# A change to a kernel

A Trainium2 kernel in raw Bass. Each change is traced through the code before it is run; then its result is given, and at the end why.

## The inputs

From the reference program:

~~~python
kernel_name = 'mk_decoder_preln_d1_seqx_r8_d09ab9'
~~~

The reference program's inputs, by name, type and shape:

~~~text
x: float32 [32, 64, 256]
ctx_512: float32 [32, 64, 64]
L0_attn_ln_q_g: float32 [256]
L0_attn_ln_q_b: float32 [256]
L0_attn_Wq: float32 [256, 256]
L0_attn_bq: float32 [256]
L0_attn_ln_kv_g: float32 [256]
L0_attn_ln_kv_b: float32 [256]
L0_attn_Wkv: float32 [256, 512]
L0_attn_bkv: float32 [512]
L0_attn_ln_h_g: float32 [16]
L0_attn_ln_h_b: float32 [16]
L0_attn_Wo: float32 [256, 256]
L0_attn_bo: float32 [256]
L0_xattn_Wq: float32 [2048, 256]
L0_xattn_w_kc_q: float32 [16, 128, 192]
L0_xattn_w_kc_kv: float32 [16, 128, 64]
L0_xattn_W_qr: float32 [16, 192, 64]
L0_xattn_W_kr: float32 [16, 64, 64]
L0_xattn_Wo: float32 [256, 2048]
L0_ffn_Wr: float32 [256, 8]
L0_ffn_Wg: float32 [8, 256, 256]
L0_ffn_Wu: float32 [8, 256, 256]
L0_ffn_Wd: float32 [8, 256, 256]
~~~

## The kernel

This version passes the check below. Parts that the changes do not touch are left out, as marked.

~~~python
from contextlib import ExitStack
import numpy as np
import concourse.bass as bass
from concourse import mybir
F32 = mybir.dt.float32
F32R = mybir.dt.float32r
I32 = mybir.dt.int32
U32 = mybir.dt.uint32
ALU = mybir.AluOpType
ACT = mybir.ActivationFunctionType
AX = mybir.AxisListType.X
EPS = 1e-5
B, S, D = 32, 64, 256
P = 128
NT = B * S // P
KD = D // P
# ... lines 17 to 20 left out
HQ = XQ // 2
E, F = 8, 256
KF = F // P
WE = 2 * KD * F + KF * D
PARTS_OF = ((0, 3), (3, 4))
CAP = [4 * P * (hi - lo) for lo, hi in PARTS_OF]
TILES = [2 * c // P + E - 1 for c in CAP]
FIRST = [0, TILES[0]]
ROWS = [-(-(E * c + (E - 1) * P) // 512) * 512 for c in CAP]
def constants():
    p = np.arange(P)
    c = {}
    c["ident"] = np.eye(P)
    c["ones"] = np.ones((P, P))
    c["half"] = np.stack([p < 64, p >= 64], 1)
    c["parity"] = np.stack([p // HD % 2 == 0, p // HD % 2 == 1], 1)
    c["parity32"] = np.stack([p // 32 % 2 == 0, p // 32 % 2 == 1], 1)
    f = (np.float32(8000.0 / 200.0) ** np.linspace(0.0, 1.0, HD // 2, dtype=np.float32)) * np.float32(200.0) / np.float32(1000.0)
    f = (np.float32(200.0) * f / np.float32(1000.0)).astype(np.float32)
    ang = ((p % S).astype(np.float32)[:, None] * f[None, :]).astype(np.float32).astype(np.float64)
    c["rotc"], c["rots"] = np.cos(ang), np.sin(ang)
    def angles(pos, dim):
        inv = (np.float32(1.0) / np.float32(10000.0) ** (np.arange(0, dim, 2, dtype=np.float32) / np.float32(dim))).astype(np.float32)
        return (pos.astype(np.float32)[:, None] * inv[None, :]).astype(np.float32).astype(np.float64)
    a = np.repeat(angles(p % S, XC), 2, axis=1)
    c["kvc"] = np.cos(a)
    c["kvs"] = np.sin(a) * np.where(np.arange(XC) < XC // 2, -1.0, 1.0)
    a = np.repeat(angles(np.arange(S), XQ), 2, axis=1)
    t = np.zeros((P, 3, 4, S))
    for j in range(3):
        i = (p % 64, 64 * (1 - p // 32 % 2) + p % 32, 32 + p % 64)[j]
        t[:, j, 0], t[:, j, 1] = np.cos(a[:, i]).T, np.sin(a[:, i]).T
        t[:, j, 2], t[:, j, 3] = np.cos(a[:, HQ + i]).T, np.sin(a[:, HQ + i]).T
    c["xrope"] = t.reshape(P, -1)
    i = np.arange(E)
    c["before"] = np.tile((i[None, :] < i[:, None]).astype(np.float64).reshape(1, -1), (P, 1))
    c["tri"] = (p[:, None] < p[None, :]).astype(np.float64)
    c["ebase"] = np.tile(np.concatenate([i * cap for cap in CAP])[None, :], (P, 1))
# ... lines 59 to 64 stand in the diff
    def __init__(self, engine):
        self.engine, self.passed = engine, {}
    def wait_ge(self, sem, n):
        if n > self.passed.get(sem.name, 0):
            self.engine.wait_ge(sem, n)
            self.passed[sem.name] = n
class Space:
    def __init__(self, nc, start):
        self.nc, self.at = nc, start
    def __call__(self, name, shape, dt=F32):
        t = self.nc.alloc_sbuf_tensor_at(name, shape, dt, offset=self.at)
        self.at += (4 * int(np.prod(shape[1:])) + 31) // 32 * 32
# ... lines 77 to 108 left out
def in_front(kind, name, c):
    return sum(when(kind, q) < when(name, c) for q in instances(kind))
def decoder(nc, a, const_dram, const_at, out):
    with ExitStack() as ctx:
        ctx.enter_context(nc.allow_non_contiguous_dma(reason="small parameter vectors"))
        sem = lambda name: ctx.enter_context(nc.semaphore(name))
        banks = ctx.enter_context(nc.psum_tensor("bank", [P, 8 * 512], F32))
        bank = [banks[:, 512 * i:512 * i + 512] for i in range(8)]
        keep = Space(nc, 16512)
        x = keep("x", [P, NT * D])
        cst = keep("cst", [P, const_at["_"]])
        C = lambda name: cst[:, const_at[name][0]:const_at[name][1]]
        stat = keep("stat", [P, 4, 6])
        mv = keep("mv", [P, 4, 2])
        rstd = keep("rstd", [P, 4])
        small = keep("small", [P, 4])
        nmax = [keep(f"nmax{i}", [P, 8]) for i in range(4)]
        csum = [keep(f"csum{i}", [P, 8]) for i in range(2)]
        inv = [keep(f"inv{i}", [P, 8]) for i in range(2)]
        ssb = [keep(f"ssb{i}", [P, 512]) for i in range(2)]
        ex = [keep(f"ex{i}", [P, 512]) for i in range(4)]
        split_at = keep.at
        xhat = keep("xhat", [P, 4, D])
        xth = keep("xth", [P, KD, 512], F32R)
        xtl = keep("xtl", [P, KD, 512], F32R)
        assert split_at + 4 * 2 * WE <= keep.at
        ident = C("ident")
        s1 = Space(nc, keep.at)
# ... lines 137 to 153 left out
        stats = s1("stats", [P, NT, 6])
        mvs = s1("mvs", [P, NT, 2])
        vars_e = s1("vars_e", [P, NT])
        tops = s1("tops", [P, 2, NT])
        rstds = s1("rstds", [P, 2, NT])
        hscale = s1("hscale", [P, NT])
# ... lines 160 to 172 left out
        w2 = Space(nc, keep.at)
        wbh = w2("wbh", [P, KD, 2, XH * HQ], F32R)
        wbl = w2("wbl", [P, KD, 2, XH * HQ], F32R)
        assert w2.at <= kept_at
        m0 = [w2(f"m0_{n}", [P, 512]) for n in range(4)]
# ... lines 178 to 184 stand in the diff
        emax = s4("emax", [P, 4])
        esum = s4("esum", [P, 4])
# ... lines 187 to 193 stand in the diff
        pick = [s4(f"pick{i}", [P, 4, E]) for i in range(2)]
        slot = s4("slot", [P, 4, E])
        slotf = s4("slotf", [P, 4, 2])
        index = s4("index", [P, NT, 2], U32)
        share = s4("share", [P, NT, 2])
        mstat = s4("mstat", [P, 4, 6])
# ... lines 200 to 216 stand in the diff
        wop = a2("wop", [P, NP, D])
        s2 = Space(nc, a2.at)
        qc = a2("qc", [P, NP, 512])
        after_scores = a2.at
        a2("first_expert", [P, WE])
        ctxs = a2("ctxs", [P, 8, XC])
        kvt = a2("kvt", [P, 8, XC])
        a2("second_expert", [P, WE - 2 * 8 * XC])
# ... lines 225 to 234 left out
        wkv_s = s2("wkv_s", [P, XH, XC])
        woT = s2("woT", [P, 2, 4, D])
        whi = Space(nc, split_at)("whi", [P, E * WE], F32R)
        low = Space(nc, after_scores)
# ... lines 239 to 245 stand in the diff
        gu = [s6(f"gu{i}", [P, F]) for i in range(2)]
        thh = [s6(f"thh{i}", [P, KF, P], F32R) for i in range(2)]
        thl = [s6(f"thl{i}", [P, KF, P], F32R) for i in range(2)]
# ... lines 249 to 263 stand in the diff
            sem("bwide_made"), sem("w1_split"), sem("kcol_made"), sem("bias_rows"), sem("crow_made"), sem("crow_split"))
        s_w1h, s_crh = sem("w1_high"), sem("crow_high")
        s_cvps, s_cvT, s_obps, s_borow = sem("value_bias_T"), sem("cvT_made"), sem("out_bias"), sem("borow_made")
        s_stat, s_mv, s_var, s_top, s_rstd, s_xhat = (
            sem("stat"), sem("mv"), sem("var"), sem("top"), sem("rstd"), sem("xhat"))
        s_xhatT, s_xth, s_xtl, s_hscale = sem("xhatT"), sem("xth"), sem("xtl"), sem("hscale_rows")
        s_qk, s_qkb, s_p01, s_p23, s_rot = sem("qk"), sem("qkb"), sem("p01"), sem("p23"), sem("rot")
        s_hsum, s_cent, s_sq, s_proj, s_val, s_hss, s_hvar = (
            sem("hsum"), sem("centred"), sem("sq"), sem("proj"), sem("values"), sem("hss"), sem("hvar"))
        s_newt, s_yn2, s_yn, s_ynT, s_keys = sem("newton"), sem("hscale"), sem("yn"), sem("ynT"), sem("keys")
        s_S, s_nmax, s_ex, s_exT, s_exs, s_av = (
            sem("S"), sem("nmax"), sem("ex"), sem("exT"), sem("exs"), sem("av"))
        s_rden, s_an, s_xb, s_anT, s_aT, s_po, s_resid = (
            sem("rden"), sem("an"), sem("xb"), sem("anT"), sem("aT"), sem("attn_out"), sem("resid"))
        s_kTp, s_kT, s_fps, s_fh, s_fold = (
            sem("keysT_ps"), sem("keysT"), sem("fold_ps"), sem("fold_high"), sem("fold_low"))
        s_oTp, s_oT, s_wpp, s_wp, s_wkp, s_wk = (
            sem("outsT_ps"), sem("outsT"), sem("out_fold_ps"), sem("out_fold"), sem("key_fold_ps"), sem("key_fold"))
        c_kvc, c_kvt, c_kvr, c_kvTp, c_kvT, c_rm0, c_ctx0 = (
            sem("kv_c"), sem("kvt"), sem("kvr"), sem("kvT_ps"), sem("kvT"), sem("rope_first"), sem("context_part"))
        c_proj, c_rm, c_ropeG, c_ropeV, c_lat, c_qb = (
            sem("c_proj"), sem("c_rm"), sem("c_ropeG"), sem("c_ropeV"), sem("c_lat"), sem("c_qb"))
        c_sum, c_inv, c_exn, c_ctxv, c_cn, c_co, c_xc = (
            sem("c_sum"), sem("c_inv"), sem("c_exn"), sem("c_ctxv"), sem("c_norm"), sem("c_out"), sem("c_x"))
        w_hi, w_lo = sem("w_high"), sem("w_low")
        r_route, r_rstd, r_xhat, r_xT, r_xTs, r_log, r_exp, r_pos, r_table = (
# ... lines 290 to 298 stand in the diff
        def load_run(e, table, run, most):
# ... lines 300 to 306 stand in the diff
        RANK_PARTS = 4
        COMBINE_AT = TILES[0] + 6
        def mm(e, o, l, r, start, stop):
            return e.matmul(o, l, r, start=start, stop=stop, skip_group_check=True)
# ... lines 311 to 321 left out
        ln_tiles = lambda g: slice((0, 2, 8)[g], (2, 8, NT)[g])
        ln_group = lambda c: 0 if c == 0 else 1 if c < 4 else 2
        cols = lambda c, t: slice(256 * (c % 2) + t * P, 256 * (c % 2) + (t + 1) * P)
        wide = lambda v: v[:, :].rearrange("p (h o) -> p h o", o=1).broadcast_to([P, 64, HD])
        qk_pair = qkb[:, :, :].rearrange("p t (h f two) -> p (t h) f two", f=8, two=2)
        qk_even, qk_odd = qk_pair[:, :, :, 0], qk_pair[:, :, :, 1]
        rot_c = C("rotc").rearrange("p (o f) -> p o f", o=1).broadcast_to([P, 64, 8])
        rot_s = C("rots").rearrange("p (o f) -> p o f", o=1).broadcast_to([P, 64, 8])
# ... lines 330 to 336 left out
        pos_bank = lambda b: bank[1] if b < 3 else bank[7]
# ... lines 338 to 353 left out
        per_head = lambda v: v[:, :].rearrange("p (n o) -> p n o", o=1).broadcast_to([P, 8, 64])
# ... lines 355 to 362 left out
        def on_v(n):
            return sum(q <= n for q in ON_V)
# ... lines 365 to 374 left out
        def tensor(e):
# ... lines 376 to 396 left out
            def half_products(blk, n):
                g, j = divmod(n, 3)
                lo = 4 * HQ * g + P * j
# ... lines 400 to 526 left out
            def keys_fold(n):
                w.wait_ge(s_kT, 10)
                bank2_free("wk", n)
                for g8 in range(8):
# ... lines 531 to 536 left out
                    else:
                        for h in range(4):
                            lo = HQ * h + 64 * (1 - h % 2)
# ... lines 540 to 610 left out
            def latents(blk, g):
# ... lines 612 to 620 left out
                for n, (j, half) in enumerate(rounds):
                    for tile_n in ((1,) if j else (0, 2)):
                        wait_rope(w, blk, 3 * g + tile_n)
                    for r in range(2):
                        for c in range(2):
                            rows = slice(64 * r, 64 * r + 64)
# ... lines 627 to 637 left out
            def cross_scores(blk, b):
# ... lines 639 to 642 left out
                for n2 in range(4):
                    if n2 == 3 or b:
                        w.wait_ge(c_qb, 8 * (blk + 1))
                    for odd in range(2):
                        rows = slice(64 * odd, 64 * odd + 64)
# ... lines 648 to 658 left out
            def contexts(blk, b, parts=(0, 1)):
# ... lines 660 to 662 left out
                w.wait_ge(r_route, RK * (blk - 1) + 5 if blk else 0)
                if b > 2:
                    w.wait_ge(c_rm, 12 * (blk + 1) + AHEAD if blk < 3 else 48)
                    w.wait_ge(r_route, RK * blk)
                if parts == (1,):
                    w.wait_ge(c_ctx0, 3 * blk + b + 1)
                for part in parts:
                    for odd in range(2):
                        rows, at = slice(64 * odd, 64 * odd + 64), 64 * (odd ^ part)
# ... lines 672 to 693 left out
            def route_T(b):
# ... lines 695 to 698 left out
                w.wait_ge(r_route, RK * b)
# ... lines 700 to 709 left out
            def route_pos(b):
                w.wait_ge(r_route, RK * b + 17)
# ... lines 712 to 762 left out
            def x_T(i):
                w.wait_ge(d_xs[i % 4], 16 * (i // 4 + 1))
                w.wait_ge(c_xc, 13)
                w.wait_ge(t_xl, i)
                transposes(e, [(bank[0][:, k * P:(k + 1) * P], xs[i % 4][:, k * P:(k + 1) * P]) for k in range(KD)]).then_inc(t_xT, 1)
            def gate_up(i, at):
                w.wait_ge(t_xl, i + 1)
                w.wait_ge(t_gu, i - 1)
# ... lines 771 to 775 left out
                last.then_inc(t_proj, 1)
            def h_T(i):
                w.wait_ge(t_gu, i + 1)
                w.wait_ge(t_hl, i)
                w.wait_ge(c_xc, 16)
                transposes(e, [(bank[3][:, k * P:(k + 1) * P], gu[i % 2][:, k * P:(k + 1) * P]) for k in range(KF)]).then_inc(t_hT, 1)
            def down(i, at):
                w.wait_ge(t_hl, i + 1)
                w.wait_ge(t_y, i - 1)
# ... lines 785 to 787 left out
                last.then_inc(t_down, 1)
            tiles = sum(TILES)
# ... lines 790 to 794 left out
            for i in range(tiles + 2):
                if i < tiles:
                    w.wait_ge(r_table, part_of(i) + 1)
# ... lines 798 to 808 left out
        def vector(e):
            w = Waits(e)
            def norm_stats(g):
# ... lines 812 to 826 left out
                e.tensor_scalar(vars_e[:, at], var, EPS, None, ALU.add).then_inc(s_var, 1)
# ... lines 828 to 840 left out
            def normed_low(c):
# ... lines 842 to 845 left out
                e.tensor_tensor(xtl[:, :, at], two_halves(bank[0]), xth[:, :, at].bitcast(F32), ALU.subtract).then_inc(s_xtl, 1)
            def rotate(c):
# ... lines 848 to 857 left out
                e.tensor_tensor(yr_pair[c % 2][:, :, :, 1], pv[2], pv[3], ALU.add).then_inc(s_rot, 1)
            def head_sums(c):
                w.wait_ge(s_rot, c + 1)
                w.wait_ge(s_cent, c)
                e.tensor_reduce(hsum[:, :], yr_head[c % 2], AX, ALU.add).then_inc(s_hsum, 1)
            def head_centred(c):
                w.wait_ge(s_hsum, c + 1)
                e.scalar_tensor_tensor(yr_head[c % 2], wide(hsum), -1.0 / HD, yr_head[c % 2], ALU.mult, ALU.add).then_inc(s_cent, 1)
            def head_squares(c):
                w.wait_ge(s_sq, c + 1)
                w.wait_ge(s_yn, c)
                e.tensor_reduce(hvar[:, :], sq[:, :, :].rearrange("p t (h d) -> p (t h) d", d=HD), AX, ALU.add).then_inc(s_hss, 1)
# ... lines 870 to 874 left out
                e.tensor_scalar(newton[:, :].bitcast(I32), hvar[:, :].bitcast(I32), 1, None, ALU.logical_shift_right).then_inc(s_newt, 1)
                e.tensor_scalar(half_v[:, :], hvar[:, :], -0.5, None, ALU.mult)
                w.wait_ge(s_newt, 11 * c + 1)
                e.tensor_scalar(hstd[:, :].bitcast(I32), newton[:, :].bitcast(I32), -1.0, float(0x5f3759df), ALU.mult, ALU.add).then_inc(s_newt, 1)
            def head_root(c):
                for n in range(3):
# ... lines 881 to 885 left out
                    e.scalar_tensor_tensor(hstd[:, :], newton[:, :], 1.5, hstd[:, :], ALU.add, ALU.mult).then_inc(s_newt, 1)
# ... lines 887 to 912 left out
            def residual(c):
                w.wait_ge(s_po, c + 1)
                w.wait_ge(s_xb, c + 1)
                e.tensor_tensor(tile(2 * c, 2), bank[2][:, :], tile(2 * c, 2), ALU.add).then_inc(s_resid, 1)
            def weights():
# ... lines 918 to 924 left out
                done = 0
                for k in range(KD):
                    for n, lo, hi in ((0, 0, D), (2, D, 3 * D)):
                        e.tensor_scalar(w1h[:, k, lo:hi], w1[:, k, lo:hi], lncol[:, n, k:k + 1], None, ALU.mult).then_inc(s_w1h, 1)
                        done += 1
                        w.wait_ge(s_w1h, done)
# ... lines 931 to 933 left out
            def bias_rows():
# ... lines 935 to 937 left out
                e.tensor_tensor(crow[:, D:3 * D], bank[5][:, :], brow[:, D:3 * D], ALU.add).then_inc(s_crow, 1)
# ... lines 939 to 942 left out
                e.tensor_copy(onesr[:, :], C("ones")).then_inc(s_csplit, 1)
# ... lines 944 to 948 left out
            def out_bias():
                w.wait_ge(s_obps, 1)
                e.tensor_tensor(borow[:, :], bank[7][:, 0:D], brow[:, 3 * D:4 * D], ALU.add).then_inc(s_borow, 1)
            def queries_fold(hp, k):
# ... lines 953 to 955 left out
                e.tensor_tensor(at(wbl), src, at(wbh).bitcast(F32), ALU.subtract).then_inc(s_fold, 1)
            def first_norm_stats():
# ... lines 958 to 966 left out
                e.tensor_scalar(small[:, 0:4], mv[:, 0:4, 1], EPS, None, ALU.add).then_inc(s_top, 1)
# ... lines 968 to 973 left out
            def first_normed_low(c):
# ... lines 975 to 977 left out
                e.tensor_tensor(xtl[:, :, half_cols(c)], two_halves(bank[0]), xth[:, :, half_cols(c)].bitcast(F32), ALU.subtract).then_inc(s_xtl, 1)
            def rope_products(blk, n):
# ... lines 980 to 991 left out
                if n in ON_V:
                    w.wait_ge(c_rm, 12 * blk + n + 1)
                    w.wait_ge(c_lat, 8 * blk + 2 * (g - 2) + 2)
                    for half, (first, second, op) in enumerate(((0, 1, ALU.subtract), (2, 3, ALU.add))):
# ... lines 996 to 1041 left out
            per_tile = lambda v: v[:, :].rearrange("p (t o) -> p t o", o=1).broadcast_to([P, 4, E])
            in_tiles = lambda v, n: v.rearrange("p (o n) -> p o n", o=1).broadcast_to([v.shape[0], n, v.shape[1]])
            def route_stats(b):
# ... lines 1045 to 1049 left out
                w.wait_ge(r_route, RK * b + 1)
                for t in range(4):
                    last = e.bn_aggr(mmv[:, t, :], mstat[:, t, :])
                last.then_inc(r_route, 1)
                w.wait_ge(r_route, RK * b + 2)
                e.tensor_scalar(mvar[:, :], mmv[:, :, 1], EPS, None, ALU.add).then_inc(r_route, 1)
            def route_norm(b):
                w.wait_ge(r_rstd, b + 1)
# ... lines 1058 to 1064 stand in the diff
                w.wait_ge(r_log, b + 1)
                e.tensor_reduce(emax[:, :], l3, AX, ALU.max).then_inc(r_route, 1)
                w.wait_ge(r_route, RK * b + 4)
                e.tensor_tensor(ew[:, :, :], l3, per_tile(emax), ALU.subtract).then_inc(r_route, 1)
            def rank_compare(b):
                mine = ew[:, :, :].rearrange("p t (i o) -> p t i o", o=1).broadcast_to([P, 4, E, E])
                other = ew[:, :, :].rearrange("p t (o j) -> p t o j", o=1).broadcast_to([P, 4, E, E])
                lower = C("before").rearrange("p (o i j) -> p o i j", o=1, j=E).broadcast_to([P, 4, E, E])
                at = RK * b
                w.wait_ge(r_exp, b + 1)
                e.tensor_tensor(cmpa[:, :, :, :], other, mine, ALU.is_gt)
                e.tensor_tensor(cmpb[:, :, :, :], other, mine, ALU.is_equal).then_inc(r_route, 1)
                w.wait_ge(r_route, at + 6)
                e.tensor_tensor(cmpb[:, :, :, :], cmpb[:, :, :, :], lower, ALU.mult).then_inc(r_route, 1)
            def rank_sum(b):
                at = RK * b
                w.wait_ge(r_route, at + 7)
                e.tensor_tensor(cmpa[:, :, :, :], cmpa[:, :, :, :], cmpb[:, :, :, :], ALU.add).then_inc(r_route, 1)
                w.wait_ge(r_route, at + 8)
                e.tensor_reduce(rank[:, :, :], cmpa[:, :, :, :], AX, ALU.add).then_inc(r_route, 1)
            def rank_chosen(b):
                at = RK * b
# ... lines 1087 to 1094 left out
                e.tensor_tensor(before[:, 1, :], before[:, 0, :], chosen[:, 0, :], ALU.add)
                e.tensor_reduce(esum[:, :], ew[:, :, :], AX, ALU.add).then_inc(r_route, 1)
                w.wait_ge(r_route, at + 11)
                e.tensor_tensor(before[:, 2, :], before[:, 1, :], chosen[:, 1, :], ALU.add)
                e.reciprocal(esum[:, :], esum[:, :]).then_inc(r_route, 1)
                w.wait_ge(r_route, at + 12)
                e.tensor_tensor(before[:, 3, :], before[:, 2, :], chosen[:, 2, :], ALU.add)
                e.tensor_tensor(ew[:, :, :], ew[:, :, :], per_tile(esum), ALU.mult).then_inc(r_route, 1)
            def rank_shares(b):
                at = RK * b
                w.wait_ge(r_route, at + 13)
                e.tensor_tensor(before[:, 4, :], before[:, 3, :], chosen[:, 3, :], ALU.add)
                for k in range(2):
                    e.scalar_tensor_tensor(pick[k][:, :, :], rank[:, :, :], float(k), ew[:, :, :], ALU.is_equal, ALU.mult).then_inc(r_route, 1)
                for k in range(2):
                    w.wait_ge(r_route, at + 14 + k)
                    e.tensor_reduce(share[:, 4 * b:4 * b + 4, k], pick[k][:, :, :], AX, ALU.add).then_inc(r_route, 1)
            def route_slots(b):
                at = RK * b
                pos = pos_bank(b)[:, 32:64].rearrange("p (t n) -> p t n", n=E)
                base = C("ebase")[:, E * (b == 3):E * (b == 3) + E]
                w.wait_ge(r_pos, b + 1)
                e.tensor_tensor(slot[:, :, :], pos, in_tiles(base, 4), ALU.add).then_inc(r_route, 1)
                w.wait_ge(r_route, at + 18)
                for k in range(2):
                    e.scalar_tensor_tensor(pick[k][:, :, :], rank[:, :, :], float(k), slot[:, :, :], ALU.is_equal, ALU.mult).then_inc(r_route, 1)
                for k in range(2):
# ... lines 1122 to 1132 stand in the diff
            def table_ends(q):
                n, cap, at = TILES[q], CAP[q], 10 * q
                w.wait_ge(r_route, RK * PARTS_OF[q][1])
# ... lines 1136 to 1159 stand in the diff
                if n == at["stats"]:
                    route_stats(b)
                elif n == at["norm"]:
                    route_norm(b)
# ... lines 1164 to 1178 left out
                elif n == at["slots"]:
# ... lines 1180 to 1186 left out
            def norm_stats(blk):
# ... lines 1188 to 1197 left out
                e.tensor_scalar(small[:, 0:4], mv[:, 0:4, 1], EPS, None, ALU.add).then_inc(s_top, 1)
            def norm_vectors(blk):
# ... lines 1200 to 1202 left out
                for t in range(4):
                    last = e.tensor_scalar(xhat[:, t, :], tile(4 * nxt + t), mv[:, t, 0:1], rstd[:, t:t + 1], ALU.subtract, ALU.mult)
# ... lines 1205 to 1210 left out
            def cross_sum(blk, b):
                i = 8 * blk + b
                w.wait_ge(s_ex, 32 + i + 1)
                if blk == 3 and b < 5:
                    w.wait_ge(c_inv, i - 1)
                    e.tensor_reduce(csum[b % 2][:, :], segments(ex[b % 4]), AX, ALU.add).then_inc(c_sum, 1)
# ... lines 1217 to 1219 left out
            def context_out(blk, b):
                i = 8 * blk + b
                w.wait_ge(c_ctxv, i + 1)
                if b > 2:
                    for part in range(2):
                        last = e.tensor_copy(qc[:, 4 * part:4 * part + 4, b * 64:(b + 1) * 64],
                                             context_banks(b)[part][:, 256 * part:256 * part + 256].rearrange("p (n s) -> p n s", s=S))
# ... lines 1227 to 1229 left out
            def norm_T(blk, k):
                w.wait_ge(s_xth, 10 + 2 * blk + k + 1)
                e.tensor_tensor(xtls[(blk + 1) % 2][:, k, :], bank[6][:, :], xths[(blk + 1) % 2][:, k, :].bitcast(F32), ALU.subtract).then_inc(s_xtl, 1)
            def cross_out(blk, t):
                w.wait_ge(c_co, 4 * blk + t + 1)
                e.tensor_tensor(tile(4 * blk + t), out_bank(blk, t)[:, 0:D], tile(4 * blk + t), ALU.add).then_inc(c_xc, 1)
            def weights_low(n):
                at = slice(WE * n, WE * (n + 1))
                w.wait_ge(w_hi, n + 1)
                e.tensor_tensor(wlo[:, at], wraw[:, at], whi[:, at].bitcast(F32), ALU.subtract).then_inc(w_lo, 1)
# ... lines 1240 to 1273 left out
                        table(0)
                    if blk == 3 and 8 <= s < 12:
                        weights_low(s - 6)
            def x_low(i):
# ... lines 1278 to 1283 stand in the diff
                e.tensor_tensor(gu[i % 2][:, :], bank[1 + i % 2][:, F:2 * F], sg[i % 2][:, :], ALU.mult).then_inc(t_gu, 1)
            def h_low(i):
                w.wait_ge(t_hh, i + 1)
                e.tensor_tensor(thl[i % 2][:, :, :], bank[3][:, 0:256].rearrange("p (k n) -> p k n", k=KF), thh[i % 2][:, :, :].bitcast(F32),
# ... lines 1288 to 1297 stand in the diff
            weights_low(7)
            cross_out(3, 3)
            x_low(1)
            for i in range(tiles + 2):
                if i < tiles:
                    gated(i)
                if 1 <= i <= tiles:
# ... lines 1305 to 1310 stand in the diff
                    table_ends(1)
                if i == ROUTE_LAST["slots"] + 2:
                    table_rows(1)
                if i >= COMBINE_AT:
                    combine(i - COMBINE_AT)
            for t in range(tiles + 2 - COMBINE_AT, NT):
                combine(t)
            e.drain().then_inc(s_phase, 1)
        def scalar(e):
            w = Waits(e)
            e.dma_start(cst[:, :], const_dram).then_inc(d_cst, 16)
            for n, s in enumerate(["L0_attn_ln_q_g", "L0_attn_ln_q_b", "L0_attn_ln_kv_g", "L0_attn_ln_kv_b"]):
                e.dma_start(lncol[:, n, :], a[s].rearrange("(k p) -> p k", p=P)).then_inc(d_ln, 16)
            for s, lo, hi in (("L0_attn_bq", 0, D), ("L0_attn_bkv", D, 3 * D), ("L0_attn_bo", 3 * D, 4 * D)):
                e.dma_start(brow[:, lo:hi], a[s].rearrange("(o n) -> o n", o=1).broadcast_to([P, hi - lo])).then_inc(d_brow, 16)
# ... lines 1326 to 1491 left out
            def route_step(b, n, at=ROUTE_AT):
# ... lines 1493 to 1498 left out
                elif n == at["exp"]:
                    w.wait_ge(r_route, RK * b + 5)
# ... lines 1501 to 1521 left out
            def x_high(i):
                w.wait_ge(t_xT, i + 1)
                w.wait_ge(t_proj, i - 2)
                e.activation(txh[i % 3][:, :, :], bank[0][:, 0:256].rearrange("p (k n) -> p k n", k=KD), ACT.Copy).then_inc(t_xh, 1)
            def silu(i):
                w.wait_ge(t_proj, i + 1)
                w.wait_ge(t_gu, i - 1)
                e.activation(sg[i % 2][:, :], bank[1 + i % 2][:, 0:F], ACT.Silu).then_inc(t_silu, 1)
            def h_high(i):
                w.wait_ge(t_hT, i + 1)
                w.wait_ge(t_down, i - 1)
                e.activation(thh[i % 2][:, :, :], bank[3][:, 0:256].rearrange("p (k n) -> p k n", k=KF), ACT.Copy).then_inc(t_hh, 1)
            def copy_out(i):
                w.wait_ge(t_down, i + 1)
                w.wait_ge(d_ys[i % 4], 16 * (i // 4))
                e.activation(ys[i % 4][:, :], bank[4 + i % 2][:, 0:D], ACT.Copy).then_inc(t_y, 1)
            tiles = sum(TILES)
# ... lines 1539 to 1542 left out
            for i in range(tiles + 2):
# ... lines 1544 to 1549 left out
                if i + 2 < tiles:
                    x_high(i + 2)
                route_step(3, i, ROUTE_LAST)
            e.drain().then_inc(s_phase, 1)
        def gpsimd(e):
# ... lines 1555 to 1559 left out
            for t in vbd:
                e.tensor_copy(t[:, :, :].rearrange("p b (n w) -> p (b n) w", w=VW)[:, :, 2 * HD:VW],
                              C("half").rearrange("p (o w) -> p o w", o=1).broadcast_to([P, 4 * NP, 2])).then_inc(s_ones, 1)
            def norm_roots(g):
                at = ln_tiles(g)
                w.wait_ge(s_top, g + 1)
                e.tensor_tensor(rstds[:, :, at], tops[:, :, at], C("power").rearrange("p (n t) -> p n t", t=NT)[:, :, at], ALU.pow).then_inc(s_rstd, 1)
            def add_bias(c):
# ... lines 1568 to 1570 left out
                e.tensor_tensor(two, two, borow[:, :].rearrange("p (o d) -> p o d", o=1).broadcast_to([P, 2, D]), ALU.add).then_inc(s_xb, 1)
            def first_norm_root():
                w.wait_ge(s_top, 4)
                e.tensor_tensor(rstd[:, 0:4], small[:, 0:4], C("power")[:, 0:4], ALU.pow).then_inc(s_rstd, 1)
# ... lines 1575 to 1581 left out
            spread_over = lambda name, lo, hi: C(name)[:, lo:hi].rearrange("p (o d) -> p o d", o=1).broadcast_to([P, 8, hi - lo])
            def context(blk):
# ... lines 1584 to 1593 left out
                e.tensor_tensor(kvr[:, :, :], kvr[:, :, :], kvt[:, :, :], ALU.add).then_inc(c_kvr, 1)
            def rope_sums(blk, n):
# ... lines 1596 to 1600 left out
                for half, (first, second, op) in enumerate(((0, 1, ALU.subtract), (2, 3, ALU.add))):
                    last = e.tensor_tensor(rope[n % 6][half][:, :], m4[n % 2][first][:, :], m4[n % 2][second][:, :], op)
                last.then_inc(c_ropeG, 1)
            def route_step(b, n, at=ROUTE_AT):
                if n == at["stats"]:
                    w.wait_ge(r_route, RK * b + 3)
                    w.wait_ge(r_xhat, b)
                    e.tensor_tensor(mrstd[:, :], mvar[:, :], C("power")[:, 0:4], ALU.pow).then_inc(r_rstd, 1)
# ... lines 1609 to 1615 stand in the diff
            def cross_normed(blk, b):
                i = 8 * blk + b
                w.wait_ge(c_inv, i + 1)
                e.tensor_tensor(segments(ex[b % 4]), segments(ex[b % 4]), per_head(inv[b % 2]), ALU.mult).then_inc(c_exn, 1)
            SCATTER_AT = [{7: (0,), 8: (1,), 9: (2, 3), 10: (4, 5), 11: (6, 7)}] * 3 + [{3: (0,), 4: (1,), 5: (2, 3), 6: (4,), 7: (5, 6), 8: (7,)}]
            for blk in range(4):
                for n in rope_tiles(blk):
# ... lines 1623 to 1625 left out
                    if n == 7 and blk < 3:
                        w.wait_ge(s_top, 4 + blk + 1)
                        w.wait_ge(s_xhat, 9 + blk)
                        e.tensor_tensor(rstd[:, 0:4], small[:, 0:4], C("power")[:, 0:4], ALU.pow).then_inc(s_rstd, 1)
                    if blk:
                        route_step(blk - 1, n)
                for s in range(13):
                    if 1 <= s < 9:
                        cross_normed(blk, s - 1)
                    if s < AHEAD and blk < 3:
                        rope_sums(blk + 1, s)
                    if blk and s in SCATTER_AT[blk]:
                        for n in SCATTER_AT[blk][s]:
# ... lines 1639 to 1662 stand in the diff
            xv = a["x"].rearrange("b s d -> (b s) d").rearrange("(t p) d -> p t d", p=P)
            e.dma_start(x3[:, 0:2, :], xv[:, 0:2, :]).then_inc(d_x0, 16)
            e.dma_start(w1[:, :, 0:D], a["L0_attn_Wq"].rearrange("(k p) n -> p k n", p=P)).then_inc(d_w1, 16)
            e.dma_start(w1[:, :, D:3 * D], a["L0_attn_Wkv"].rearrange("(k p) n -> p k n", p=P)).then_inc(d_w1, 16)
# ... lines 1667 to 1671 left out
            for n, s in enumerate(["L0_attn_ln_h_g", "L0_attn_ln_h_b"]):
                for r in range(8):
                    e.dma_start(hcol[r * HD:(r + 1) * HD, n:n + 1], a[s].rearrange("(d o) -> d o", o=1)).then_inc(d_hcol, 16)
            for t in range(2):
                e.dma_start(wqr_s[:, :, t, :], a["L0_xattn_W_qr"][:, t * HQ:(t + 1) * HQ, :].rearrange("h q r -> q h r")).then_inc(d_keys, 16)
            e.dma_start(wkr_s[:, :, :], a["L0_xattn_W_kr"].rearrange("h d r -> d h r")).then_inc(d_keys, 16)
            e.dma_start(wq_s[:, :, :], a["L0_xattn_Wq"].rearrange("(h k) i -> k h i", k=XK)).then_inc(d_stage, 16)
# ... lines 1679 to 1685 stand in the diff
            w.wait_ge(s_fold, 16)
            cv = a["ctx_512"].rearrange("b l d -> l b d")
            def context_load(blk):
                w.wait_ge(c_kvt, blk)
                for h in range(2):
                    e.dma_start(ctxs[64 * h:64 * h + 64, :, :], cv[:, blk * 8:blk * 8 + 8, :]).then_inc(d_ctx, 16)
            def expert_load(n):
                for m, name in enumerate(["L0_ffn_Wg", "L0_ffn_Wu"]):
                    to = wraw[:, WE * n:WE * n + 2 * F * KD].rearrange("p (k f) -> p k f", k=KD)[:, :, F * m:F * (m + 1)]
                    e.dma_start(to, a[name][n].rearrange("(k p) f -> p k f", p=P)).then_inc(d_wexp[n // 2], 16)
                to = wraw[:, WE * n + 2 * F * KD:WE * (n + 1)].rearrange("p (k f) -> p k f", k=KF)
# ... lines 1697 to 1708 left out
            w.wait_ge(c_lat, 32)
            for n in range(5, E):
                expert_load(n)
            at = {}
# ... lines 1713 to 1727 stand in the diff
                e.dma_start(ov[:, lo:hi, :], x3[:, lo:hi, :]).then_inc(d_out, 16)
            tiles = sum(TILES)
# ... lines 1730 to 1744 stand in the diff
            block.tensor(tensor)
            block.vector(vector)
            block.scalar(scalar)
            block.gpsimd(gpsimd)
# ... lines 1749 to 1753 left out
def kernel(**inputs):
# ... lines 1755 to 1757 left out
    arrays, aps = {}, {}
    def give(name, array):
        arrays[f"in_{name}"] = array
        return nc.dram_tensor(f"in_{name}", array.shape, mybir.dt.from_np(array.dtype), kind="ExternalInput").ap()
    for name in _INS:
        aps[name] = give(name, np.ascontiguousarray(inputs[name]))
    parts, at, n = [], {}, 0
    for name, c in constants().items():
        at[name] = (n, n + c.shape[1])
# ... lines 1767 to 1772 stand in the diff
    return run_bass_kernel_spmd(nc, [arrays], core_ids=[0]).results[0]["out"]
~~~

## The check

Each version is built for the chip and then run in the instruction-level simulator with its race detector on. The run must end, and the outputs must be finite and agree with the reference within bounds. A version can fail by a data race, a semaphore race, a deadlock, NaN or inf, wrong values, a read of memory that it has not written, or a refusal by the build. The simulator fills memory that was never written with NaN and refuses most reads of bytes that still belong to an earlier tile.

## Change 1, to the kernel above

~~~diff
--- before.py
+++ after.py
@@ -59,6 +59,8 @@
     c["le"] = np.tile((i[None, :] <= i[:, None]).astype(np.float64).reshape(1, -1), (P, 1))
     c["fill"] = np.tile(P * np.arange(CAP[0] // P)[None, :], (P, 1))
     c["iota"] = np.tile(np.arange(TILES[0])[None, :], (P, 1))
+    c["part"] = p[:, None]
+    c["rows2"] = 2 * (p[:, None] + P * np.arange(4)[None, :])
     c["power"] = np.tile(np.array([[-0.5] * NT + [0.5] * NT]), (P, 1))
     return {k: np.ascontiguousarray(v, dtype=np.float32) for k, v in c.items()}
 class Waits:
@@ -178,7 +180,7 @@
         kvT = w2("kvT", [P, 8, XC])
         xths = [xth, w2("xth1", [P, KD, 512], F32R)]
         xtls = [xtl, w2("xtl1", [P, KD, 512], F32R)]
-        after_folds = max(w2.at, keep.at + 4 * E * WE + 18 * 4 * D)
+        after_folds = max(w2.at, keep.at + 4 * E * WE + 18 * 4 * D + 128)
         s4 = Space(nc, after_folds)
         wr = s4("wr", [P, KD, E])
         ew = s4("ew", [P, 4, E])
@@ -187,7 +189,7 @@
         rank = s4("rank", [P, 4, E])
         compared = Space(nc, s4.at)
         cmpa, cmpb = s4("cmpa", [P, 4, E, E]), s4("cmpb", [P, 4, E, E])
-        past, pastgap = compared("past", [1, TILES[0], E]), compared("pastgap", [1, TILES[0], E])
+        past, pastgap = compared("past", [P, TILES[0], E]), compared("pastgap", [P, TILES[0], E])
         assert compared.at <= s4.at
         chosen = s4("chosen", [P, 4, E])
         before = s4("before", [P, 5, E])
@@ -200,17 +202,19 @@
         mmv = s4("mmv", [P, 4, 2])
         mvar = s4("mvar", [P, 4])
         mrstd = s4("mrstd", [P, 4])
-        mxhat = s4("mxhat", [P, 4, D])
+        mxhat = s4("mxhat", [P, 4, D + 2])
         mxT = s4("mxT", [P, KD, 512])
-        full = s4("full", [1, E, CAP[0] // P])
-        ntile = s4("ntile", [1, E])
-        upto = s4("upto", [1, E, E])
-        ends = s4("ends", [1, E])
-        gap = s4("gap", [1, E])
-        expert = s4("expert", [1, TILES[0]])
-        rowf = s4("rowf", [1, TILES[0]])
-        eoff = s4("eoff", [1, sum(TILES)], I32)
-        row = s4("row", [1, sum(TILES)], I32)
+        full = s4("full", [P, E, CAP[0] // P])
+        ntile = s4("ntile", [P, E])
+        upto = s4("upto", [P, E, E])
+        ends = s4("ends", [P, E])
+        gap = s4("gap", [P, E])
+        expert = s4("expert", [P, TILES[0]])
+        rowf = s4("rowf", [P, TILES[0]])
+        eoff = s4("eoff", [P, sum(TILES)], I32)
+        row = s4("row", [P, sum(TILES)], I32)
+        own = s4("own", [P, sum(TILES)])
+        place = s4("place", [P, sum(TILES)], U32)
         kept = Space(nc, s4.at)
         kvr = kept("kvr", [P, 8, XC])
         a2 = Space(nc, max(s1.at, kept.at))
@@ -239,7 +243,7 @@
         wlo = low("wlo", [P, E * WE], F32R)
         wraw = Space(nc, after_scores)("wraw", [P, E * WE])
         s6 = Space(nc, keep.at + 4 * E * WE)
-        xs = [s6(f"xs{i}", [P, D]) for i in range(4)]
+        xs = [s6(f"xs{i}", [P, D + 2]) for i in range(4)]
         txh = [s6(f"txh{i}", [P, KD, P], F32R) for i in range(3)]
         txl = [s6(f"txl{i}", [P, KD, P], F32R) for i in range(3)]
         sg = [s6(f"sg{i}", [P, F]) for i in range(2)]
@@ -249,15 +253,16 @@
         assert s6.at <= after_folds
         s7 = Space(nc, s4.at)
         ys = [s7(f"ys{i}", [P, D]) for i in range(4)]
-        gb = [s7(f"gb{i}", [P, D]) for i in range(8)]
+        gb = [s7(f"gb{i}", [P, 2, D]) for i in range(4)]
         assert s7.at <= after_scores
-        slots = [nc.dram_tensor(f"slots{i}", (ROWS[i], D), F32, kind="Internal").ap() for i in range(2)]
+        slots = [nc.dram_tensor(f"slots{i}", (ROWS[i], D + 2), F32, kind="Internal").ap() for i in range(2)]
+        results = nc.dram_tensor("results", (2 * NT * P + P, D), F32, kind="Internal").ap()
         d_cst, d_x0, d_x1, d_w1, d_ln = sem("d_cst"), sem("d_x0"), sem("d_x1"), sem("d_w1"), sem("d_ln")
         d_brow, d_hcol, d_wo1, d_stage, d_keys, d_outs = sem("d_brow"), sem("d_hcol"), sem("d_wo1"), sem("d_stage"), sem("d_keys"), sem("d_outs")
         d_ctx, d_wr, d_out = sem("d_ctx"), sem("d_wr"), sem("d_out")
         d_wexp = [sem(f"d_wexp{i}") for i in range(E // 2)]
         d_fill, d_scat = sem("d_fill"), sem("d_scat")
-        d_xs, d_ys, d_gb = ([sem(f"d_{n}{i}") for i in range(k)] for n, k in (("xs", 4), ("ys", 4), ("gb", 8)))
+        d_xs, d_ys, d_gb = ([sem(f"d_{n}{i}") for i in range(k)] for n, k in (("xs", 4), ("ys", 4), ("gb", 4)))
         s_phase = sem("phase")
         s_zero, s_ones = sem("vbd_zero"), sem("vbd_ones")
         s_bwide, s_w1, s_kcol, s_bias, s_crow, s_csplit = (
@@ -290,9 +295,9 @@
             sem("route"), sem("r_rstd"), sem("r_xhat"), sem("r_xT"), sem("r_xTs"), sem("r_logits"), sem("r_exp"), sem("r_pos"),
             sem("r_table"))
         r_tab = sem("r_tab")
-        t_xT, t_xh, t_xl, t_proj, t_silu, t_gu, t_hT, t_hh, t_hl, t_down, t_y, t_comb = (
+        t_xT, t_xh, t_xl, t_proj, t_silu, t_gu, t_hT, t_hh, t_hl, t_down, t_y, t_comb, t_place = (
             sem("t_xT"), sem("t_xhigh"), sem("t_xlow"), sem("t_proj"), sem("t_silu"), sem("t_gu"), sem("t_hT"), sem("t_hhigh"),
-            sem("t_hlow"), sem("t_down"), sem("t_y"), sem("t_comb"))
+            sem("t_hlow"), sem("t_down"), sem("t_y"), sem("t_comb"), sem("t_place"))
         def part_of(i):
             return int(i >= FIRST[1])
         RUNS = {i: range(i, min(i + 8, FIRST[q] + TILES[q])) for q in range(2) for i in range(FIRST[q], FIRST[q] + TILES[q], 8)}
@@ -300,7 +305,7 @@
             return nc.values_load_multi_w_load_instructions(
                 table[0:1, run[0]:run[-1] + 1], engines=[e.engine], min_val=0, max_val=most,
                 skip_runtime_bounds_check_because="the table's rows and experts are bounded by the shapes")[1]
-        RK = 24
+        RK = 26
         ROUTE_AT = {"stats": 6, "norm": 7, "T": 9, "logits": 10, "max": 10, "exp": 11, "rank": 11, "pos": 12, "slots": 13}
         AHEAD = 6
         ROUTE_LAST = {"stats": 0, "norm": 2, "T": 4, "logits": 6, "max": 6, "exp": 8, "rank": 9, "pos": 13, "slots": 14}
@@ -1058,7 +1063,7 @@
                 w.wait_ge(d_scat, 128 * b)
                 w.wait_ge(r_xT, b)
                 for t in range(4):
-                    last = e.tensor_scalar(mxhat[:, t, :], tile(4 * b + t), mmv[:, t, 0:1], mrstd[:, t:t + 1], ALU.subtract, ALU.mult)
+                    last = e.tensor_scalar(mxhat[:, t, 0:D], tile(4 * b + t), mmv[:, t, 0:1], mrstd[:, t:t + 1], ALU.subtract, ALU.mult)
                 last.then_inc(r_xhat, 1)
             def route_max(b):
                 l3 = bank[7][:, 0:4 * E].rearrange("p (t n) -> p t n", n=E)
@@ -1122,11 +1127,13 @@
                     w.wait_ge(r_route, at + 19 + k)
                     e.tensor_reduce(slotf[:, :, k], pick[k][:, :, :], AX, ALU.add).then_inc(r_route, 1)
                 w.wait_ge(r_route, at + 22)
+                e.tensor_scalar(mxhat[:, :, D], C("rows2"), 2.0 * 4 * P * b, None, ALU.add).then_inc(r_route, 1)
+                e.tensor_copy(mxhat[:, :, D + 1], slotf[:, :, 0]).then_inc(r_route, 1)
                 e.tensor_copy(index[:, 4 * b:4 * b + 4, :], slotf[:, :, :]).then_inc(r_route, 1)
             def route_count(b):
-                w.wait_ge(r_route, RK * b + 23)
-                count = pos_bank(b)[0:1, 64:64 + E].rearrange("p (n o) -> p n o", o=1).broadcast_to([1, E, CAP[0] // P])
-                e.tensor_tensor(full[:, :, :], count, in_tiles(C("fill")[0:1], E), ALU.is_gt).then_inc(r_route, 1)
+                w.wait_ge(r_route, RK * b + 25)
+                count = pos_bank(b)[:, 64:64 + E].rearrange("p (n o) -> p n o", o=1).broadcast_to([P, E, CAP[0] // P])
+                e.tensor_tensor(full[:, :, :], count, in_tiles(C("fill"), E), ALU.is_gt).then_inc(r_route, 1)
             def table(q):
                 table_ends(q)
                 table_rows(q)
@@ -1136,24 +1143,26 @@
                 w.wait_ge(r_tab, at)
                 e.tensor_reduce(ntile[:, :], full[:, :, :], AX, ALU.add).then_inc(r_tab, 1)
                 w.wait_ge(r_tab, at + 1)
-                e.tensor_tensor(upto[:, :, :], C("le")[0:1].rearrange("p (i j) -> p i j", j=E), in_tiles(ntile[:, :], E), ALU.mult)
+                e.tensor_tensor(upto[:, :, :], C("le").rearrange("p (i j) -> p i j", j=E), in_tiles(ntile[:, :], E), ALU.mult)
                 e.tensor_scalar(gap[:, :], ntile[:, :], -float(P), float(cap), ALU.mult, ALU.add).then_inc(r_tab, 1)
                 w.wait_ge(r_tab, at + 2)
                 e.tensor_reduce(ends[:, :], upto[:, :, :], AX, ALU.add).then_inc(r_tab, 1)
                 w.wait_ge(r_tab, at + 3)
-                number = C("iota")[0:1, 0:n].rearrange("p (n o) -> p n o", o=1).broadcast_to([1, n, E])
+                number = C("iota")[:, 0:n].rearrange("p (n o) -> p n o", o=1).broadcast_to([P, n, E])
                 e.tensor_tensor(past[:, 0:n, :], number, in_tiles(ends[:, :], n), ALU.is_ge).then_inc(r_tab, 1)
             def table_rows(q):
                 n, at = TILES[q], 10 * q
                 mine = slice(FIRST[q], FIRST[q] + n)
                 w.wait_ge(r_tab, at + 4)
+                e.tensor_scalar(own[:, mine], C("iota")[:, 0:n], float(P), C("part"), ALU.mult, ALU.add)
                 e.tensor_reduce(expert[:, 0:n], past[:, 0:n, :], AX, ALU.add)
                 e.tensor_tensor(pastgap[:, 0:n, :], past[:, 0:n, :], in_tiles(gap[:, :], n), ALU.mult).then_inc(r_tab, 1)
                 w.wait_ge(r_tab, at + 5)
                 e.tensor_scalar(eoff[:, mine], expert[:, 0:n], float(E - 1), float(WE), ALU.min, ALU.mult)
                 e.tensor_reduce(rowf[:, 0:n], pastgap[:, 0:n, :], AX, ALU.add).then_inc(r_tab, 1)
                 w.wait_ge(r_tab, at + 6)
-                e.scalar_tensor_tensor(row[:, mine], C("iota")[0:1, 0:n], float(P), rowf[:, 0:n], ALU.mult, ALU.add).then_inc(r_tab, 4)
+                e.tensor_tensor(own[:, mine], own[:, mine], rowf[:, 0:n], ALU.add).then_inc(r_tab, 1)
+                e.scalar_tensor_tensor(row[:, mine], C("iota")[:, 0:n], float(P), rowf[:, 0:n], ALU.mult, ALU.add).then_inc(r_tab, 3)
                 w.wait_ge(r_tab, at + 10)
                 e.drain().then_inc(r_table, 1)
             def route_step(b, n, at=ROUTE_AT):
@@ -1278,6 +1287,11 @@
                 w.wait_ge(t_xh, i + 1)
                 e.tensor_tensor(txl[i % 3][:, :, :], bank[0][:, 0:256].rearrange("p (k n) -> p k n", k=KD), txh[i % 3][:, :, :].bitcast(F32),
                                 ALU.subtract).then_inc(t_xl, 1)
+            def places(i):
+                w.wait_ge(t_xT, i + 1)
+                w.wait_ge(r_tab, 10 * (part_of(i) + 1))
+                x = xs[i % 4]
+                e.scalar_tensor_tensor(place[:, i:i + 1], x[:, D + 1:D + 2], own[:, i:i + 1], x[:, D:D + 1], ALU.not_equal, ALU.add).then_inc(t_place, 1)
             def gated(i):
                 w.wait_ge(t_silu, i + 1)
                 w.wait_ge(t_hT, i - 1)
@@ -1288,10 +1302,9 @@
                                 ALU.subtract).then_inc(t_hl, 1)
             def combine(t):
                 for k in range(2):
-                    n = 2 * t + k
-                    w.wait_ge(d_gb[n % 8], 16 * (n // 8 + 1))
-                    w.wait_ge(t_comb, n)
-                    e.scalar_tensor_tensor(tile(t), gb[n % 8][:, :], share[:, t, k:k + 1], tile(t), ALU.mult, ALU.add).then_inc(t_comb, 1)
+                    w.wait_ge(d_gb[t % 4], 16 * (t // 4 + 1))
+                    w.wait_ge(t_comb, 2 * t + k)
+                    e.scalar_tensor_tensor(tile(t), gb[t % 4][:, k, :], share[:, t, k:k + 1], tile(t), ALU.mult, ALU.add).then_inc(t_comb, 1)
             tiles = sum(TILES)
             weights_low(6)
             x_low(0)
@@ -1305,6 +1318,8 @@
                     h_low(i - 1)
                 if i + 2 < tiles:
                     x_low(i + 2)
+                if i < tiles:
+                    places(i)
                 route_step(3, i, ROUTE_LAST)
                 if i == ROUTE_LAST["slots"] + 1:
                     route_count(3)
@@ -1609,7 +1624,7 @@
             def scatter(b, n):
                 q = int(b == 3)
                 t, k = divmod(n, 2)
-                w.wait_ge(r_route, RK * b + 23)
+                w.wait_ge(r_route, RK * b + 25)
                 w.wait_ge(d_fill, 32)
                 e.indirect_dma_start(out=slots[q][:, :], out_offset=bass.IndirectOffsetOnAxis(ap=index[:, 4 * b + t, k:k + 1], axis=0),
                                      in_=mxhat[:, t, :], in_offset=None).then_inc(d_scat, 16)
@@ -1639,24 +1654,18 @@
                             scatter(blk - 1, n)
                     if blk < 3 and s == 12:
                         context(blk + 1)
-            def gather(t):
-                q = int(t >= 12)
-                for k in range(2):
-                    n = 2 * t + k
-                    w.wait_ge(t_comb, n - 7)
-                    e.indirect_dma_start(out=gb[n % 8][:, :], out_offset=None, in_=slots[q][:, :],
-                                         in_offset=bass.IndirectOffsetOnAxis(ap=index[:, t, k:k + 1], axis=0)).then_inc(d_gb[n % 8], 16)
+            def store(i):
+                w.wait_ge(t_place, i + 1)
+                w.wait_ge(t_y, i + 1)
+                e.indirect_dma_start(out=results[:, :], out_offset=bass.IndirectOffsetOnAxis(ap=place[:, i:i + 1], axis=0),
+                                     in_=ys[i % 4][:, :], in_offset=None).then_inc(d_ys[i % 4], 16)
             route_step(3, 0, ROUTE_LAST)
-            for n in range(8):
-                w.wait_ge(t_xT, ROUTE_LAST["slots"] + 4 + n)
-                scatter(3, n)
-            for b in range(4):
-                done = TILES[0] if b < 3 else sum(TILES)
-                for j in range(4):
-                    w.wait_ge(d_ys[j], 16 * len(range(j, done, 4)))
-                for t in range(4 * b, 4 * b + 4):
-                    w.wait_ge(t_xT, min(COMBINE_AT + t, sum(TILES)))
-                    gather(t)
+            for i in range(sum(TILES)):
+                n = i - ROUTE_LAST["slots"]
+                if 0 <= n < 8:
+                    w.wait_ge(t_xT, ROUTE_LAST["slots"] + 4 + n)
+                    scatter(3, n)
+                store(i)
             e.drain().then_inc(s_phase, 1)
         def sync(e):
             w = Waits(e)
@@ -1679,7 +1688,7 @@
             e.dma_start(wkc_s[:, :, :], a["L0_xattn_w_kc_q"].rearrange("h k q -> k h q")).then_inc(d_stage, 16)
             w.wait_ge(d_cst, 16)
             for d in slots:
-                some = cst[:, 0:4 * D].rearrange("p (o d) -> p o d", o=1).broadcast_to([P, d.shape[0] // (4 * P), 4 * D])
+                some = a["fill"].rearrange("p (o d) -> p o d", o=1).broadcast_to([P, d.shape[0] // (4 * P), 4 * (D + 2)])
                 e.dma_start(d.rearrange("(p n r) d -> p n (r d)", p=P, r=4), some).then_inc(d_fill, 16)
             w.wait_ge(s_S, 16)
             w.wait_ge(s_yn, 8)
@@ -1713,15 +1722,19 @@
             def load(i):
                 q = part_of(i)
                 w.wait_ge(t_xT, i - 3)
+                w.wait_ge(t_place, i - 3)
                 w.wait_ge(r_table, q + 1)
                 w.wait_ge(d_scat, 128 * PARTS_OF[q][1])
                 if i in RUNS:
                     at.update(zip(RUNS[i], load_run(e, row, RUNS[i], ROWS[q] - P)))
                 e.dma_start(xs[i % 4][:, :], slots[q][bass.ds(at[i], P), :]).then_inc(d_xs[i % 4], 16)
-            def store(i):
-                q = part_of(i)
-                w.wait_ge(t_y, i + 1)
-                e.dma_start(slots[q][bass.ds(at[i], P), :], ys[i % 4][:, :]).then_inc(d_ys[i % 4], 16)
+            rv = results[0:2 * NT * P, :].rearrange("(t p k) d -> p t k d", p=P, k=2)
+            def results_load(t):
+                done = TILES[0] if t < 12 else sum(TILES)
+                for j in range(4):
+                    w.wait_ge(d_ys[j], 16 * len(range(j, done, 4)))
+                w.wait_ge(t_comb, 2 * (t - 3))
+                e.dma_start(gb[t % 4][:, :, :], rv[:, t, :, :]).then_inc(d_gb[t % 4], 16)
             ov = out.rearrange("b s d -> (b s) d").rearrange("(t p) d -> p t d", p=P)
             def result(lo, hi):
                 w.wait_ge(t_comb, 2 * hi)
@@ -1730,15 +1743,18 @@
             for i in range(6):
                 load(i)
             for i in range(tiles + 2):
-                if i >= 2:
-                    store(i - 2)
                 if i + 6 < tiles:
                     load(i + 6)
+                if 0 <= i - COMBINE_AT + 2 < 12:
+                    results_load(i - COMBINE_AT + 2)
                 if i in (COMBINE_AT + 5, COMBINE_AT + 9):
                     result(i - COMBINE_AT - 5, i - COMBINE_AT - 1)
-            for lo, hi in ((8, 13), (13, 14), (14, 15), (15, 16)):
-                result(lo, hi)
-            w.wait_ge(d_out, 16 * 6)
+            result(8, 12)
+            for t in range(12, NT):
+                results_load(t)
+            for t in range(12, NT):
+                result(t, t + 1)
+            w.wait_ge(d_out, 16 * 7)
             w.wait_ge(s_phase, 4)
             e.nop()
         with nc.Block() as block:
@@ -1767,6 +1783,7 @@
         n += c.shape[1]
         parts.append(c)
     at["_"] = n
+    aps["fill"] = give("fill", np.full((P, 4 * (D + 2)), 2.0 * NT * P, dtype=np.float32))
     const = give("constants", np.ascontiguousarray(np.concatenate(parts, axis=1)))
     out = nc.dram_tensor("out", (B, S, D), F32, kind="ExternalOutput").ap()
     decoder(nc, aps, const, at, out)
~~~

### Trace

1. The hunks in order.
- Constants `part` [P,1] and `rows2` [P,4].
- `after_folds` grows by 128 bytes.
- `past`, `pastgap`, `full`, `ntile`, `upto`, `ends`, `gap`, `expert`, `rowf`, `eoff` and `row` go from 1 to P partitions; `own` and `place` are new; `mxhat` and `xs` widen to D+2.
- `gb` becomes 4 of [P,2,D]; `slots` widen; DRAM `results` has 2*NT*P+P rows.
- Semaphores: `d_gb` 8 to 4, new `t_place`; `RK` 24 to 26.
- Vector: `route_norm`, `route_slots`, `route_count`, the table functions, `places`, `combine`.
- GpSimd: `scatter` waits 25; `gather` is replaced by an indirect `store`.
- Sync: fill from `a["fill"]`, `load` waits `t_place`, `store` is removed, `results_load` is new, seven results.

2. Space. Each `xs` is 258*4 = 1032 bytes, padded to 1056: +32 times 4 = 128. The other s6 buffers are 6+2+2+2+2 = 14 of 1024 bytes, and with four `xs` that is 18*1024+128, exactly the new `after_folds` term. The assert holds. `own` and `place` hold 46 words, 192 bytes each. The shapes that gain partitions keep their bytes per partition. Growth is small.

3. Route counting. After `at + 22` come `rows2` (23), `slotf` into D+1 (24) and `index` (25). `route_count` waits RK*b+25 and adds one: 26 = RK. `scatter` waits 25, so all three writes precede it. Could the D columns overwrite a scatter still reading `mxhat`? `route_norm` waits `d_scat, 128 * b` earlier on the same engine, so block b-1 has landed.

4. Counts on all partitions. `full` now reads `pos_bank(b)[:, 64:64 + E]`. The matmul in `route_pos` that writes columns 64:72 stands in left-out lines. `before` has five groups of E, matching columns 32:72, and columns 32:64 are already read on all P. The printed lines show no narrower write, but do not settle it.

5. Table counting, q=0: ntile 1, gap 2, ends 3, past 4, pastgap 5, rowf 6, the `own` sum 7, row +3 = 10. The `at + 10` wait is met only by all of them. `own` is first written after `at + 4` without an increment, then read after `at + 6`. VectorE is strict FIFO, and the semaphores of two later instructions are waited on in between. That covers the read-after-write hazard that the Trainium skill (VectorE: DVE Perf Modes) warns of.

6. Values. Token = 512b+128t+p; `rows2` + 1024b = 2*token. `own` = 128*i + gaps + p, the row number in `slots[q]`, and D+1 holds the k=0 slot in the same numbering (`ebase` per part). So `(x[D+1] != own) + x[D]` gives 2*token for k=0 and 2*token+1 for k=1. `rv` splits rows as (t p k), which agrees. Every number is below 2^24. Padding rows hold 4096 everywhere: place is 4097, or 4096 when own is 4096. Both lie within 4224 rows. Padding activations are large but finite, and reach only the dump rows.

7. Fill. ROWS are 13312 and 5120, so n = 26 and 10, with last dim 4*258 on both sides. `a["fill"]` is given in `kernel` before `decoder`. Both DMAs raise `d_fill`, and the scatters wait for 32. Padding is written before any load.

8. `places` and `load`. `places(i)` waits t_xT i+1, which follows tensor's `d_xs` wait. `load(i)` waits t_xT and t_place at i-3, so both readers of tile i-4 are done. For i=31, r_tab 20 comes from trip 16. Store 0 waits t_place 1 and t_y 1. `copy_out(4)` waits d_ys[0] at 16, hence store 0 has read `ys[0]`.

9. Deadlock? TILES are 31 and 15, sum 46. GpSimd at i=14 waits t_xT 18, after stores 0 to 13. `x_T(17)` needs `x_low(16)` in vector trip 14, whose chain needs `copy_out` near 11 or 12, so stores 7 or 8, already issued. `scatter(3,0)` needs the slots step of trip 14, which follows `places(14)`. At i=21, t_xT 25 likewise. `load(31)` at sync trip 25 needs d_scat 512, reached from i=21. COMBINE_AT is 37: `results_load(0)` comes at sync trip 35 and `results_load(4)` at trip 39 waits t_comb 2, from vector trip 37, whose loads were issued by trip 33. `result(0,4)` at trip 42 needs t_comb 8; loads to 7 are issued. `result(4,8)` comes at 46, then (8,12) and four singles: seven, matching `16 * 7`. The cycle does not close.

10. `gb` reuse: load t waits t_comb 2(t-3), so `combine(t-4)` has used both halves. `d_gb[t % 4]` at 16*(t//4+1) is exact, since successive loads on one semaphore are ordered by that wait. `d_ys[j]` for done=31 is 128, 128, 128, 112; stores i and i+4 on one semaphore are ordered through `copy_out`, so those counts mean what they say.

11. Do unordered accesses meet in `results`? Loads for t<12 read rows below 3072, while stores 31 to 45 write rows from 3072 up and the dump rows. The rows are disjoint, though the store's operand names `results[:, :]`. Stores i and i+1 have no wait between them and both may write row 4097: 46*128 = 5888 rows for 4096 results leaves 1792 padding rows. The Trainium skill (DMA: Bandwidth & Descriptors) says nothing orders DMAs across the engines, and that a repeated index within one scatter keeps one writer's data. No load reads rows 4096 or above, so no value depends on the winner. As memory accesses, though, these writes are unordered. The passing kernel issues eight scatters into `slots[q][:, :]` without waits, so whole-operand overlap of scatters on this queue is not by itself refused. That does not decide repeated rows, and this point stays open.

12. Operands. `place` is U32 from fp32 inputs in SBUF, all starting at partition 0; `own[:, i:i+1]` and `C("part")` are per-partition scalars. GpSimd touches no PSUM. Indirect DMA is issued from GpSimd, as required.

13. Weighing. Index arithmetic, counts, reuse waits and progress hold. The riskiest access is the indirect store into `results`: real rows are unique and their reads are closed by the `d_ys` waits in `results_load`; the dump rows have unordered writers but no reader. A race report on them is the main danger, and the left-out count matmul is second. A pass is the narrowly likelier outcome.

Verdict before the run: it passes the check (chance of passing: 60 in 100).

### Result

The version failed with a data race.

~~~text
RaceCondition: Single-core race (core 0)
WRITE(results) without proper synchronization with prior op WRITE(results) that updates d_ys3 to 16, but this WRITE only waited on d_ys3 >= 0. Both are SDMA packets (numbered per (queue, engine) ring, over the whole run, in the order their producers registered them): prior is packets on SWDGE queue 0 (qPoolDynamic) engines 8,9,10,11,12,13,14,15 (#27 on engine 0); current is packets on SWDGE queue 0 (qPoolDynamic) engines 8,9,10,11,12,13,14,15 (#30 on engine 0): the two DMAs spray these bytes over their engines differently (or the simulator does not know which engine moves which byte of one of  [cut]
Prior Instruction I-10644 :  PL DMACopy out=[dt.float32@results_set:[[256, 4224], [1, 256]]] in=[dt.float32@ys3_215_set:[[256, 128], [1, 256]], dt.uint32@place_157_set+3:[[46, 128], [1, 1]], R[Pool_last_index_10642]] queue=qPoolDynamic mode=Copy oob_is_err=True cce_op=AluOpType.bypass single_packet=False ant_dge_precooked=False  update:S[d_ys3]+=16
Current Instruction I-10659 :  PL DMACopy out=[dt.float32@results_set:[[256, 4224], [1, 256]]] in=[dt.float32@ys2_214_set:[[256, 128], [1, 256]], dt.uint32@place_157_set+6:[[46, 128], [1, 1]], R[Pool_last_index_10657]] queue=qPoolDynamic mode=Copy oob_is_err=True cce_op=AluOpType.bypass single_packet=False ant_dge_precooked=False  update:S[d_ys2]+=16
~~~

## Trying a fix

Step 11 left this open: the stores on `ys3` and `ys2`, with index columns 3 and 6 of `place`, likely meet in a dump row, and `d_ys3` is waited on only at 0. `store` must await its predecessor's DMA; widening `results` alone changes no index.

~~~diff
--- before.py
+++ after.py
@@ -1658,4 +1658,5 @@
                 w.wait_ge(t_place, i + 1)
                 w.wait_ge(t_y, i + 1)
+                w.wait_ge(d_ys[(i - 1) % 4], 16 * ((i + 3) // 4))
                 e.indirect_dma_start(out=results[:, :], out_offset=bass.IndirectOffsetOnAxis(ap=place[:, i:i + 1], axis=0),
                                      in_=ys[i % 4][:, :], in_offset=None).then_inc(d_ys[i % 4], 16)
~~~

Store i-1 is number (i+3)//4 on its semaphore, so its full count has arrived before store i is issued, and the chain orders all 46 stores. For i = 0 the count is 0. The next increment of that semaphore comes from store i+3, issued later on GpSimd, so the wait is exact. A DMA already issued needs nothing further, so no cycle arises. Repeated dump rows within one store remain, unread; a hidden fault in the later loads is the main risk. Chance of passing: 80 in 100.

The patched version passed the check.

The run confirms the cause in step 11 and the wait; the patched version was not run on a chip. The patch adds more order than needed: a store that writes no dump row also waits for its predecessor, giving up the overlap of stores. The wait is not the only cure, so "must" above is too strong: dump rows of its own for each store that can be in flight would also keep the writes of different stores apart. Rows repeated within one store likely remain, where no wait can help, and nothing reads them. No other printed store or scatter shows the slip.

## Why change 1 failed

Two DMAs that may write the same bytes need an order between them, for example a wait for the earlier one's full completion count before the later is issued; the Trainium skill's DMA page gives that wait. Before the change, each store wrote `slots[q][bass.ds(at[i], P), :]`, 128 rows of its own tile, so the writes were disjoint without a wait.

On a chip, `rv` covers only rows 0 to 4095, so nothing reads the contested row: only the checker objects (not run).

The trace in hindsight. Step 11 found the fault: "Stores i and i+1 have no wait between them and both may write row 4097", with 1792 padding rows. It left the point open; step 13 then made a pass narrowly likelier. The unchecked assumption was that a write without a reader might escape a race detector. The check fails a version for a data race; whether a value depends on the winner is a different question.

The comparison with the eight scatters into `slots[q][:, :]` showed only that whole-operand overlap is tolerated. Their protection is the indices: every token has its own slot for each of its two choices, so no two scatters touch one row. The matmul behind those slots is left out, but two tokens in one row would have spoiled the outputs of the kernel that passes. Set beside 4097 for padding, that difference pointed to a refusal.

The named pair is 3 and 6 rather than neighbours, which fits padding only in some tiles. The patched version passed with the stores ordered and the shared dump rows kept, so the missing order between stores was the fault. The counts recounted here, 5888, 1792, 3072 and 128, 128, 128, 112, stand.

To carry over. Where two DMAs may write the same bytes, as indirect stores that send padding to a shared dump row do, check that something orders the later one after the earlier one's completion, for example a wait, direct or through another engine, for the earlier one's full completion count; the race detector refuses two unordered writes even if nothing reads the row.
